# A change to a kernel

A Trainium2 kernel in raw Bass. Each change is traced through the code before it is run; then its result is given, and at the end why.

## The inputs

The reference program's inputs, by name, type and shape:

~~~text
x: float32 [3125, 128]
src: int32 [103125]
dst: int32 [103125]
edge_attr_10: float32 [103125, 10]
edge_attr_4: float32 [103125, 4]
edge_weight: float32 [103125]
node_vec1: float32 [3125, 1]
L0_gnn_W_neigh1: float32 [128, 128]
L0_gnn_b_neigh1: float32 [128]
L0_gnn_W_self1: float32 [128, 128]
L0_gnn_b_self1: float32 [128]
L0_gnn_W_neigh2: float32 [128, 128]
L0_gnn_b_neigh2: float32 [128]
L0_gnn_W_self2: float32 [128, 128]
L0_gnn_b_self2: float32 [128]
L1_gnn_W1: float32 [128, 128]
L1_gnn_b1: float32 [128]
L1_gnn_W2: float32 [128, 64]
L1_gnn_b2: float32 [64]
L1_gnn_W3: float32 [64, 128]
L1_gnn_b3: float32 [128]
L1_gnn_W4: float32 [128, 128]
L1_gnn_b4: float32 [128]
L2_gnn_W_fc1: float32 [10, 100]
L2_gnn_W_fc2: float32 [100, 128]
L2_gnn_W_sc0: float32 [32, 32]
L2_gnn_W_sc1: float32 [32, 32]
L2_gnn_W_l1_0: float32 [32, 32]
L2_gnn_W_l1_1: float32 [32, 32]
L2_gnn_W_l2_0: float32 [64, 32]
L2_gnn_W_l2_1: float32 [64, 32]
L2_gnn_W_alpha: float32 [64, 1]
L3_gnn_ip_w1: float32 [128, 256]
L3_gnn_ip_b1: float32 [256]
L3_gnn_ip_ln_w: float32 [256]
L3_gnn_ip_ln_b: float32 [256]
L3_gnn_ip_w2: float32 [256, 128]
L3_gnn_ip_b2: float32 [128]
L3_gnn_pn_w: float32 [128]
L3_gnn_pn_b: float32 [128]
L3_gnn_ta_w1: float32 [1, 128]
L3_gnn_ta_b1: float32 [128]
L3_gnn_ta_ln_w: float32 [128]
L3_gnn_ta_ln_b: float32 [128]
L3_gnn_ta_w2: float32 [128, 128]
L3_gnn_ta_b2: float32 [128]
L3_gnn_g1_w: float32 [128, 128]
L3_gnn_g1_att_src: float32 [4, 32]
L3_gnn_g1_att_dst: float32 [4, 32]
L3_gnn_g1_ew: float32 [128, 128]
L3_gnn_g1_att_edge: float32 [4, 32]
L3_gnn_g1_b: float32 [128]
L3_gnn_g2_w: float32 [128, 128]
L3_gnn_g2_att_src: float32 [4, 32]
L3_gnn_g2_att_dst: float32 [4, 32]
L3_gnn_g2_ew: float32 [128, 128]
L3_gnn_g2_att_edge: float32 [4, 32]
L3_gnn_g2_b: float32 [128]
L3_gnn_n1_w: float32 [128]
L3_gnn_n1_b: float32 [128]
L3_gnn_n2_w: float32 [128]
L3_gnn_n2_b: float32 [128]
~~~

## The kernel

This version passes the check below. Parts that the changes do not touch are left out, as marked.

~~~python
from contextlib import ExitStack
import numpy as np
import concourse.bass as bass
from concourse import mybir
F32 = mybir.dt.float32
I32 = mybir.dt.int32
BF16 = mybir.dt.bfloat16
F16 = mybir.dt.float16
F8 = mybir.dt.float8e4
U8 = mybir.dt.uint8
ALU = mybir.AluOpType
ACT = mybir.ActivationFunctionType
AX = mybir.AxisListType.X
P = 128
# ... lines 15 to 20 left out
BUCKETS = -(-N // P)
NP = BUCKETS * P
TILES = -(-E // P)
EP = TILES * P
RUN = TILES
ITEMS = TILES + BUCKETS - 1
RING = 16
TURNS = -(-ITEMS // RING)
ITEMS_RUN = TURNS * RING
IBLK = -(-ITEMS_RUN // P)
IPAD = IBLK * P
# ... lines 32 to 34 left out
ZLOOK = 42
ZCOLS = ZLOOK * ZR
ZTILES = TILES - ZCOLS
ZQUADS = ZTILES // 4
assert ZQUADS * 4 == ZTILES
TQUADS = -(-TILES // 4)
FRONT = 32
RW = D + HEADS
ZMAX_AT = (316, 292)
SEG_AFTER, PROB_AFTER, SSEG_AFTER = 8, 60, 60
BIG = 1e30
FAR = float(1 << 20)
LN_EPS = 1e-5
CHUNKS = [(c, min(c + 512, NP)) for c in range(0, NP, 512)]
SLOT = 3232
MID = NP // 2
GROUP = 4
LEAD = 2
QUADS = RING // GROUP
TW_COLS = GROUP * P
STEPS = TURNS * QUADS
EW = ITEMS_RUN * P
SPLIT = 208
EA_SPLITS = 10 * EW // P // SPLIT
# ... lines 59 to 65 stand in the diff
CW = CBLOCKS * P
assert CBLOCKS * CDIGITS >= BUCKETS
LOST = 8
CSPLIT = NP // 2
PASSES = 6
NARROW = (3, 4)
H2 = 64
COUNTS = BUCKETS * NP // 4
WEIGHTS = ["wn1", "ws1", "wn2", "ws2", "gcn0", "gcn1", "gcn2", "gcn3", "wy", "wsc", "wl2a", "wl2b",
           "walpha", "wfc2", "ipw1a", "ipw1b", "ipw2a", "ipw2b", "taw2", "gw0", "gw1", "ident"]
VECS = ["bn1", "bs1", "bn2", "bs2", "gb0", "gb1", "gb2", "gb3", "ipb1a", "ipb1b", "lnwa", "lnwb", "lnba",
        "lnbb", "ipb2", "pnw", "pnb", "tab2", "g1b", "g2b", "n1w", "n1b", "n2w", "n2b"]
def gnn_kernel(nc, io, out):
    with ExitStack() as ctx:
        def sb(name, shape, dt=F32):
            return ctx.enter_context(nc.sbuf_tensor(name, shape, dt))
        sems = {}
        def S(name):
            if name not in sems:
                sems[name] = ctx.enter_context(nc.semaphore(name))
            return sems[name]
        def dram(name, shape, dt=F32):
            return nc.dram_tensor(name, shape, dt).ap()
        ps = ctx.enter_context(nc.psum_tensor("ps", [P, 8 * 512], F32))
# ... lines 90 to 110 left out
        z = edge[:, 16 * RUN:20 * RUN]
        dloc = sb("dloc", [P, IPAD])
        srcI = sb("srcI", [P, IPAD], I32)
        src_scan = sb("src_scan", [P, RUN], I32)
        keep = sb("keep", [P, RUN])
        still = sb("still", [P, RUN])
        bk_row = sb("bk_row", [1, ITEMS_RUN], I32)
        quad_row = sb("quad_row", [1, ITEMS_RUN // GROUP], I32)
        rings = sb("rings", [P, 2 * RING * P])
        rows = rings[:, 0:RING * P]
        hot = rings[:, RING * P:2 * RING * P]
        idx_ring = sb("idx_ring", [P, RING], I32)
        node = sb("node", [P, 24 * BUCKETS])
        def nd(i, k=1):
            return node[:, i * BUCKETS:(i + k) * BUCKETS]
        nodeid, cnt, rowptr, nextptr, deg, invdeg, has, dinv = (nd(i) for i in range(8))
        a8, aeloop8 = nd(8, 8), nd(16, 8)
        nodei = sb("nodei", [P, 3 * BUCKETS], I32)
        rowsel, end_i, start_i = (nodei[:, i * BUCKETS:(i + 1) * BUCKETS] for i in range(3))
        gat = sb("gat", [P, 24 * BUCKETS])
        zmax, sseg, ploop, rs = (gat[:, 4 * i * BUCKETS:4 * (i + 1) * BUCKETS] for i in range(4))
        am = gat[:, 16 * BUCKETS:24 * BUCKETS]
        small = sb("small", [P, 48])
        spread = rings[:, 2 * RING * P - 2 * BUCKETS:2 * RING * P]
        root, rstd = spread[:, 0:BUCKETS], spread[:, BUCKETS:2 * BUCKETS]
# ... lines 136 to 141 stand in the diff
        item_f, thresh = rows[:, 0:8 * IBLK], rows[:, P:P + BUCKETS]
        item_i = sb("item_i", [P, 2 * IBLK], I32)
        thresh_i = sb("thresh_i", [P, BUCKETS - 1], I32)
        keepT = sb("keepT", [8, 2 * P])
        carry = hot[0:8, 0:P + 1]
        carry_in = sb("carry_in", [P, 8])
        rp_d = dram("rp_d", [NP + P])
        item_d = dram("item_d", [2, IPAD], I32)
        alt_tab = dram("alt_tab", [NP, D])
        nodevec_d = dram("nodevec_d", [2, NP])
        tabs = [dram(f"tab{i}", [NP, RW if i else D]) for i in range(3)]
        rows_d = dram("rows_d", [P, (FRONT + ITEMS_RUN + GROUP) * D])
        z_d = dram("z_d", [EP, 4])
        seg_d = dram("seg_d", [EP, 8])
        run8_d = dram("run8_d", [EP, 8])
        run4_d = [dram(f"run4_{i}", [EP, 4]) for i in range(4)]
        p_d = [dram(f"p_{i}", [EP, 4]) for i in range(2)]
        tw_d = dram("tw_d", [3, EW])
        ea16_d = dram("ea16_d", [30, EW], BF16)
        tw16_d = dram("tw16_d", [9, EW], BF16)
        hid_w_d = dram("hid_w_d", [3, 10, 100], BF16)
        tw1_w_d = dram("tw1_w_d", [3, 3, P], BF16)
        ae_d = dram("ae_d", [EW, 8])
        def cut(a, k):
            return a.rearrange("p (a b) -> p a b", b=k)
        deg_bc, xT, attr_bc = G[0], G[1], G[5]
        tile_row = G[2][0:1, 0:IPAD].bitcast(I32)
        parts16 = [mem[:, 4 * SLOT + i * CSPLIT:4 * SLOT + (i + 1) * CSPLIT].bitcast(BF16) for i in range(3)]
        rest = rings[:, 0:NP]
        rest_narrow = cut(rings[:, 0:BUCKETS * H2], H2)
        high_narrow, middle_narrow = (cut(parts16[0], P)[:, :, i * H2:(i + 1) * H2] for i in range(2))
        low_narrow = cut(parts16[2], P)[:, :, 0:H2]
# ... lines 174 to 178 left out
        src_hot = mem[:, 2 * SLOT:2 * SLOT + CRING * CW // 2].bitcast(BF16)
        dst_hot = hot[:, 0:CRING * P // 2].bitcast(BF16)
        packed = [mem[:, 2 * SLOT + CRING * CW // 2 + i * CW:2 * SLOT + CRING * CW // 2 + (i + 1) * CW].bitcast(I32)
                  for i in range(2)]
        times16_at = 2 * SLOT + CRING * CW // 2 + 2 * CW
        times16 = mem[:, times16_at:times16_at + CW].bitcast(I32)
# ... lines 185 to 203 left out
        ae_ring = G[2][:, IPAD + 4 * TW_COLS:IPAD + 4 * TW_COLS + RING * 8]
# ... lines 205 to 209 left out
        prob_rows = big[:, SLOT:SLOT + IBLK * 512]
        ea_ring = big[0:90, 6 * SLOT:6 * SLOT + RING * P // 2].bitcast(BF16)
        sums, scT = edge[:, 0:2 * NP], edge[:, 2 * NP:3 * NP]
        sums_from_1 = mem[:, 7 * SLOT - 256:7 * SLOT + 2 * NP]
        alphaT, convT = edge[:, 0:NP], edge[:, NP:2 * NP]
        sh_rows = edge[:, 0:IBLK * 512]
        shT = edge[:, 3 * NP:3 * NP + 4 * IPAD]
        after = 3 * NP + 4 * IPAD
# ... lines 218 to 220 left out
        slot6 = 6 * SLOT + RING * P
# ... lines 222 to 240 left out
        edgew = G[6][:, 3 * ITEMS_RUN:3 * ITEMS_RUN + 4 * D]
        z_v, run_v = (a.rearrange("p (j h) -> p j h", h=4) for a in (z, run))
        fill_v, ae_v = (a.rearrange("p (j h) -> p j h", h=8) for a in (fillw, ae))
        t_time, t_var, t_one = (G[6][:, i * ITEMS_RUN:(i + 1) * ITEMS_RUN] for i in range(3))
        LOADS = 6
        HALF = RING // 2
# ... lines 247 to 250 left out
        def z_steps(eng, parts, most):
# ... lines 252 to 259 left out
                step(0, s, parts, first=True)
            with eng.Fori(1, last + 1) as i:
                for s in range(2):
                    step(i, s, parts)
            for s in range(most):
                step(last + 1, s, [x for x in parts if x[1] > s])
        def pass_done(n):
            return n + 1 if n < 2 else 2 + len(CHUNKS) * (n - 1)
        def conv_chunk(k, c):
            return k * len(CHUNKS) + c + 1
        def norm_chunk(n, c):
            return (n - 1) * len(CHUNKS) + c + 1
        def sums_at(g, j):
            return (4 + 2 * (g % 2)) * 512 + j * 256
        def group_step(i, g, parts, first=False):
            for part, lag in parts:
                if g >= lag:
                    part(i, i * QUADS + (g - lag), g - lag)
                elif not first:
                    part(i - 1, i * QUADS + (g - lag), g - lag + QUADS)
        def tiles_in(g, slot, q):
            return GROUP * 16 * (TURNS + g * ((TQUADS - slot + 3) // 4) + q // 4 + 1)
        def tiles_out(g, slot, n):
            return 16 * (1 + g * ((TQUADS - slot + 3) // 4) + n)
# ... lines 284 to 289 stand in the diff
        ctx.enter_context(nc.allow_non_contiguous_dma(reason="small node-major arrays"))
        block = ctx.enter_context(nc.Block())
        @block.sync
        def _(sp):
            def load(dst, src, sem="loads"):
                sp.dma_start(dst, src).then_inc(S(sem), 16)
            load(big[:, 0:RUN].bitcast(I32), io["dst_ext"][0:EP].rearrange("(p j) -> p j", p=P), "scan_loads")
            load(big[:, RUN:2 * RUN].bitcast(I32), io["dst_ext"][1:EP + 1].rearrange("(p j) -> p j", p=P), "scan_loads")
            load(big[:, 2 * RUN:3 * RUN].bitcast(I32), io["dst_first"].unsqueeze(0).to_broadcast([P, TILES]), "scan_loads")
            load(W[:], io["weights"])
            load(V[:], io["vectors"])
            load(src_look, io["src_rows"].rearrange("t e -> (t e)")[ZTILES * P:EP].rearrange("(p j) -> p j", p=P))
            load(split_in[0][:, 0:100], io["wfc1"])
            load(att[:], io["att"])
            load(small[:, 16:20], io["ta_cols"])
            load(t_time, io["ew_jp"].rearrange("(p j) -> p j", p=P), "ew_in")
            load(edgew[:, 0:2 * D], io["edgew"], "ew_in")
            load(edgew[:, 2 * D:4 * D], io["att_edge"].to_broadcast([P, 2 * D]), "ew_in")
            sp.wait_ge(S("tw_prep"), 5)
            for r, row in enumerate((t_time, t_var, t_one)):
                sp.dma_start(tw_d[r].rearrange("(p j) -> p j", p=P), row).then_inc(S("tw_out"), 16)
            sp.wait_ge(S("setup"), 3)
            sp.dma_start(rp_d[0:NP].rearrange("(b p) -> p b", p=P), rowptr).then_inc(S("node_out"), 16)
            sp.dma_start(rp_d[NP:NP + P].rearrange("(p b) -> p b", p=P), small[:, 0:1]).then_inc(S("node_out"), 16)
# ... lines 314 to 318 left out
            for r in range(2):
                sp.dma_start(item_d[r].rearrange("(c p) -> p c", p=P),
                             item_i[:, r * IBLK:(r + 1) * IBLK]).then_inc(S("node_out"), 16)
            sp.wait_ge(S("node_out"), 64)
            load(bk_row[:], item_d[0:1, 0:ITEMS_RUN], "item_in")
            load(first_tiles, item_d[1:2, 0:ITEMS_RUN], "item_in")
# ... lines 325 to 377 left out
            load(tile_row, item_d[1:2, :], "item_in")
            sp.wait_ge(S("item_in"), 48)
# ... lines 380 to 382 left out
            def feature_step(i, g):
                def features(u, n, at):
                    sp.dma_start(ea_ring[:, u * P:(u + n) * P], ea16_d[:, bass.ds(at, n * P)].unsqueeze(1)
                                 .to_broadcast([30, 3, n * P])).then_inc(S(f"load_in{g}"), 16)
                first = sp.value_load(quad_tile[0:1, bass.ds(i * QUADS + g, 1)], min_val=0, max_val=TILES)
                with sp.If(first > 0):
                    hold(sp, S("hid_ps"), i * QUADS + (g + 1))
                    features(g * GROUP, GROUP, first * P)
                    sp.sem_inc(S(f"load_in{g}"), 16 * (GROUP - 1))
                with sp.Else():
                    hold(sp, S("hid_ps"), i * QUADS + (g + 1))
                    for j in range(GROUP):
                        t = sp.value_load(tile_row[0:1, bass.ds(i * RING + g * GROUP + j, 1)], min_val=0,
                                          max_val=TILES - 1)
                        features(g * GROUP + j, 1, t * P + P)
            def edge_turn(i, last=False):
                for g in range(QUADS):
                    if g + LEAD < QUADS:
                        feature_step(i, g + LEAD)
                    elif not last:
                        feature_step(i + 1, g + LEAD - QUADS)
                    sp.wait_ge(S("tw1"), i * QUADS + (g + 1))
                    sp.dma_start(tw_ring[:, g % 2 * TW_COLS:(g % 2 + 1) * TW_COLS],
                                 tw16_d[:, bass.ds(i * (QUADS * TW_COLS) + g * TW_COLS, TW_COLS)].unsqueeze(1)
                                 .to_broadcast([9, 3, TW_COLS])).then_inc(S(f"tw_in{g % 2}"), 16)
            def store_terms(i, n):
                sp.wait_ge(S("tw_copied"), n)
                sp.dma_start(ae_d[bass.ds(i * (RING * P), RING * P), :].rearrange("(p j) h -> p (j h)", p=P),
# ... lines 411 to 414 left out
            with sp.Fori(1, TURNS - 1) as i:
                edge_turn(i)
                store_terms(i - 1, i * QUADS + 3)
            edge_turn(TURNS - 1, last=True)
            store_terms(TURNS - 2, STEPS - QUADS + 3)
# ... lines 420 to 431 left out
            def spill(slot, q):
                sp.dma_start(rows_d[:, bass.ds(q * (GROUP * D) + FRONT * D, GROUP * D)].rearrange("p (t f) -> p t f", f=D),
                             tile_ring[slot][:, :, 0:D]).then_inc(S(f"tile_out{slot}"), 16)
            def spill_terms(slot, q):
                sp.dma_start(z_d[bass.ds(q * (GROUP * P), GROUP * P), :].rearrange("(t e) h -> e t h", e=P),
# ... lines 437 to 466 left out
        def _(pool):
# ... lines 468 to 471 left out
            pool.iota(item_f[:, 0:IBLK], [[P, IBLK]], base=0, channel_multiplier=1,
# ... lines 473 to 475 left out
            def gather(dst, table, index, sem):
                pool.indirect_dma_start(dst, None, table, bass.IndirectOffsetOnAxis(index, 0)).then_inc(S(sem), 16)
            pool.wait_ge(S("setup"), 2)
            for b in range(BUCKETS):
                gather(G[2][:, b * P:(b + 1) * P].bitcast(I32), io["dst_rows"], rowsel[:, b:b + 1], "ptr_rows")
            pool.wait_ge(S("setup"), 6)
            for c in range(IBLK):
                ix = item_i[:, IBLK + c:IBLK + c + 1]
                gather(G[3][:, c * P:(c + 1) * P].bitcast(I32), io["dst_rows"], ix, "item_rows")
                gather(G[4][:, c * P:(c + 1) * P].bitcast(I32), io["src_rows"], ix, "item_rows")
# ... lines 486 to 503 left out
            def gather_pass(n, table, pre=""):
                with pool.Fori(0, TURNS) as i:
                    for u in range(RING):
                        if u % HALF == 0:
                            hold(pool, S(pre + "idx_ready"), i * 2 + (2 * n * TURNS + u // HALF + 1))
                        gather(rows[:, u * P:(u + 1) * P], table, idx_ring[:, u:u + 1], f"{pre}row_in{u // GROUP}")
            def node_gather(dst, table, sem, width):
                for b in range(BUCKETS):
                    gather(dst[:, b * width:(b + 1) * width], table, end_i[:, b:b + 1], sem)
# ... lines 513 to 522 left out
            for c in range(IBLK):
                gather(sh_rows[:, c * 512:(c + 1) * 512], io["ea4_rows"], item_i[:, IBLK + c:IBLK + c + 1], "sh_rows")
            pool.wait_ge(S("table_out"), 16)
            for u in range(ITEMS_RUN):
                k = u // GROUP
                if u % GROUP == 0 and k >= QUADS:
                    pool.wait_ge(S("msg"), k - QUADS + 3)
                gather(rows[:, u % RING * P:(u % RING + 1) * P], tabs[0], srcI[:, u:u + 1], f"row_in{k % QUADS}")
# ... lines 531 to 541 left out
            for g in range(2):
# ... lines 543 to 554 left out
                for b in range(BUCKETS):
                    pool.indirect_dma_start(
                        seg_d, bass.IndirectOffsetOnAxis(start_i[:, b:b + 1], 0), am[:, b * 8:(b + 1) * 8], None,
# ... lines 558 to 561 left out
                for c in range(IBLK):
                    gather(prob_rows[:, c * 512:(c + 1) * 512], p_d[g].rearrange("(t e) h -> t (e h)", e=P),
                           item_i[:, IBLK + c:IBLK + c + 1], "prob_rows")
# ... lines 565 to 570 left out
        def _(pe):
# ... lines 572 to 580 left out
            def item_turn(x, sem):
                for c in range(IBLK):
# ... lines 583 to 616 left out
            def gather_pass(n):
                clear()
                with pe.Fori(0, TURNS) as i:
                    for u in range(RING):
                        b = pe.value_load(bk_row[0:1, bass.ds(i * RING + u, 1)], min_val=0, max_val=BUCKETS - 1)
                        if u % GROUP == 0:
                            pe.wait_ge(S(f"alt_row_in{u // GROUP}"), i * (16 * GROUP) + 16 * GROUP * (n * TURNS + 1))
                        pe.wait_ge(S("alt_item_ready"), i * RING + (n * ITEMS_RUN + u + 1))
                        pe.matmul(ps[:, bass.ds(b * P, P)], rows[:, u * P:(u + 1) * P], hot[:, u * P:(u + 1) * P],
                                  start=False, stop=False, skip_group_check=True).then_inc(S("alt_item_done"), 1)
            def weighted_pass(m):
                clear()
                with pe.Fori(0, TURNS) as i:
                    for g in range(QUADS):
                        one_bucket = pe.value_load(quad_row[0:1, bass.ds(i * QUADS + g, 1)], min_val=0, max_val=BUCKETS)
                        def product(place, u):
                            return pe.matmul(ps[:, bass.ds(place, P)], hot[:, u * P:(u + 1) * P],
                                             rows[:, u * P:(u + 1) * P], start=False, stop=False, skip_group_check=True)
                        with pe.If(one_bucket > 0):
                            pe.wait_ge(S("item_ready"), i * QUADS + (m * TURNS * QUADS + g + 1))
                            for u in range(g * GROUP, (g + 1) * GROUP):
                                last = product(one_bucket * P, u)
                            last.then_inc(S("item_done"), GROUP)
                        with pe.Else():
                            pe.wait_ge(S("item_ready"), i * QUADS + (m * TURNS * QUADS + g + 1))
                            for u in range(g * GROUP, (g + 1) * GROUP):
                                b = pe.value_load(bk_row[0:1, bass.ds(i * RING + u, 1)], min_val=0, max_val=BUCKETS - 1)
                                product(b * P + P, u).then_inc(S("item_done"), 1)
            def count_edges():
                for k in range(CBLOCKS):
                    pe.matmul(packed_sum[:, k * P:(k + 1) * P], zeros[:], zeros[:], start=True, stop=False,
                              skip_group_check=True)
# ... lines 649 to 659 stand in the diff
                                             src_hot[:, c * CW + k * P:c * CW + (k + 1) * P],
                                             dst_hot[:, c * P:(c + 1) * P], start=False, stop=False,
                                             skip_group_check=True)
                        last.then_inc(S("count_done"), 1)
            def sum_rows(n, alt, finish):
                def product(part, k, a, b):
                    pe.matmul(ps[:, a:b], parts16[part][:, k * P:(k + 1) * P], counts[:, k, a:b],
                              start=(part == 0 and k == 0), stop=False, skip_group_check=True)
                with pe.If(alt > 0):
                    pe.wait_ge(S("y"), pass_done(n))
                    gather_pass(n)
                    for c in range(len(CHUNKS)):
                        finish(c)
                with pe.Else():
                    if n in NARROW:
                        pe.wait_ge(S("high_part"), pass_done(n))
                        pe.wait_ge(S("middle_part"), n + 1)
                        for k in range(BUCKETS):
                            for a, b in CHUNKS:
                                product(0, k, a, b)
                        pe.wait_ge(S("low_part"), n + 1)
                        for c, (a, b) in enumerate(CHUNKS):
                            for k in range(BUCKETS):
                                half = k % 2 * H2
                                pe.matmul(ps[half:half + H2, a:b], parts16[2][:, k * P:k * P + H2], counts[:, k, a:b],
# ... lines 685 to 697 left out
            pe.sem_inc(S("item_done"), RING)
            pe.sem_inc(S("alt_item_done"), RING)
            pe.sem_inc(S("count_done"), CRING)
# ... lines 701 to 710 left out
            for k in range(2):
                for c in range(IBLK):
# ... lines 713 to 716 left out
            pe.wait_ge(S("item_in"), 32)
# ... lines 718 to 779 left out
            pe.wait_ge(S("sh_rows"), 16 * IBLK)
# ... lines 781 to 795 left out
            def by_dest(i, k, g):
                one_bucket = pe.value_load(quad_row[0:1, bass.ds(k, 1)], min_val=0, max_val=BUCKETS)
                pe.wait_ge(S("msg"), k + 3)
                pe.wait_ge(S("summed"), k * GROUP + GROUP)
                def products(together):
                    for j in range(GROUP):
                        o, u = sums_at(g, 0 if together else j), g * GROUP + j
                        m = ((g % 2) * GROUP + j) * 256
                        last = pe.matmul(ps[:, o:o + 256], hot[:, u * P:(u + 1) * P], msg_ring[:, m:m + 256],
# ... lines 805 to 811 left out
            def tw_first(i, k, g, begin=False):
                pe.wait_ge(S(f"tw_in{g % 2}"), i * (16 * QUADS // 2) + 16 * (g // 2 + 1))
# ... lines 814 to 834 left out
            pe.sem_inc(S("hid_ps"), QUADS)
# ... lines 836 to 842 left out
            for g in range(QUADS):
                group_step(0, g, parts, first=True)
            parts[1] = (tw_first, 0)
            with pe.Fori(1, TURNS) as i:
                for g in range(QUADS):
# ... lines 848 to 851 left out
            for half in range(2):
                pe.wait_ge(S("sums"), half + 1)
                for b in range(BUCKETS):
                    last = pe.transpose(ps[:, b * P:(b + 1) * P], sums[:, (2 * b + half) * P:(2 * b + half + 1) * P], ident)
# ... lines 856 to 897 left out
            for g in range(2):
# ... lines 899 to 914 left out
                pe.wait_ge(S("prob_rows"), 16 * IBLK * (g + 1))
# ... lines 916 to 931 left out
        def _(act):
# ... lines 933 to 949 left out
            act.sem_inc(S("count_zeroed"), 1)
# ... lines 951 to 965 left out
            for b in range(BUCKETS):
                if b < BUCKETS - 1:
                    last_item = act.value_load(thresh_i[0:1, b:b + 1], min_val=0, max_val=ITEMS)
                    hold(act, S("count_done"), last_item + (CRING + 1))
                else:
                    act.wait_ge(S("count_done"), ITEMS_RUN + CRING)
                nc.scalar.copy(packed[b % 2], packed_sum).then_inc(S("count_copied"), 1)
                act.wait_ge(S("count_copied"), 4 * b + 1)
                nc.scalar.activation(packed_sum, packed_sum, ACT.Copy, scale=0.0).then_inc(S("count_zeroed"), 1)
                unpack(b)
            alt = alt_flag(act)
            def high(n, a, b, done):
                act.wait_ge(S("y"), done)
                if n in NARROW:
                    nc.scalar.copy(high_narrow[:, a // P:b // P, :],
                                   cut(G[2][:, a:b], P)[:, :, 0:H2]).then_inc(S("high_part"), 1)
# ... lines 982 to 1024 left out
            def silu(i, k, g):
                act.wait_ge(S("hid_ps"), k + QUADS + 1)
# ... lines 1027 to 1030 left out
            def copy_w(i, k, g):
                hold(act, S("w_ps"), k + 3)
                hold(act, S("msg"), k + 1)
                for j in range(GROUP):
                    src = ps[:, 512 + j * P:512 + (j + 1) * P]
                    dst = w_ring[:, ((g % 2) * GROUP + j) * P:((g % 2) * GROUP + j + 1) * P]
                    nc.scalar.activation(dst[:, 0:2 * MUL], src[:, 0:2 * MUL], ACT.Copy,
                                         scale=shT[:, bass.ds(k * (4 * GROUP) + 4 * j, 1)])
                a, b = (cut(t, P)[:, :, 2 * MUL:P] for t in (w_ring[:, (g % 2) * 512:(g % 2 + 1) * 512],
# ... lines 1040 to 1049 left out
            for g in range(QUADS):
                group_step(0, g, parts, first=True)
            with act.Fori(1, TURNS) as i:
                for g in range(QUADS):
# ... lines 1054 to 1062 left out
            for g in range(2):
# ... lines 1064 to 1099 left out
                def load_rows(i, q, tiles_done):
                    for slot in range(4):
                        hold(act, S(f"tile_out{slot}"), tiles_done(slot))
                    k = i * QUADS + q
                    one_bucket = act.value_load(quad_row[0:1, bass.ds(k, 1)], min_val=0, max_val=BUCKETS)
                    with act.If(one_bucket > 0):
                        hold(act, S("item_done"), k * GROUP + (g * ITEMS_RUN + GROUP))
                        act.dma_start(rows[:, q * GROUP * P:(q + 1) * GROUP * P],
                                      rows_d[:, bass.ds((k * GROUP + (FRONT + 1) - one_bucket) * D, GROUP * D)]
                                      ).then_inc(S(f"load_in{q}"), 16)
                        act.sem_inc(S(f"load_in{q}"), 48)
                    with act.Else():
                        hold(act, S("item_done"), k * GROUP + (g * ITEMS_RUN + GROUP))
                        for j in range(GROUP):
                            u = q * GROUP + j
                            b = act.value_load(bk_row[0:1, bass.ds(i * RING + u, 1)], min_val=0, max_val=BUCKETS - 1)
                            act.dma_start(rows[:, u * P:(u + 1) * P],
                                          rows_d[:, bass.ds((i * RING + (u + FRONT) - b) * D, D)]
                                          ).then_inc(S(f"load_in{q}"), 16)
                with act.Fori(0, TQUADS // 4) as i:
                    for q in range(QUADS):
                        load_rows(i, q, lambda slot: i * 16 + tiles_out(g, slot, 1 if slot <= q else 0))
                for i in range(TQUADS // 4, TURNS):
                    for q in range(QUADS):
                        load_rows(i, q, lambda slot: tiles_out(g, slot, (min(i * QUADS + q, TQUADS - 1) - slot) // 4 + 1))
# ... lines 1125 to 1133 left out
        def _(dve):
            vec = nc.vector
            count = [0]
            def link(ins):
                count[0] += 1
                ins.then_inc(S("dve_link"), 1)
                dve.wait_ge(S("dve_link"), count[0])
# ... lines 1141 to 1149 left out
            link(vec.tensor_copy(big[:, SLOT:SLOT + 3 * RUN], big[:, 0:3 * RUN].bitcast(I32)))
# ... lines 1151 to 1158 left out
            for b in range(BUCKETS):
                link(vec.tensor_scalar(hot[:, 0:RUN], first, nodeid[:, b:b + 1], None, ALU.is_lt, ALU.add,
# ... lines 1161 to 1178 left out
            vec.tensor_reduce(attw[:], cut(edgew[:, 0:2 * D], C), AX, ALU.add).then_inc(S("tw_prep"), 1)
# ... lines 1180 to 1187 left out
            link(vec.tensor_copy(G[3], G[2].bitcast(I32)))
            link(vec.tensor_tensor(cut(G[3], P), cut(G[3], P), wide(nodeid, P), ALU.is_lt))
            link(vec.tensor_reduce(deg, cut(G[3], P), AX, ALU.add))
# ... lines 1191 to 1195 left out
            link(vec.tensor_scalar(invdeg, deg, 1.0, None, ALU.max))
            link(vec.reciprocal(invdeg, invdeg))
            link(vec.tensor_scalar(has, deg, 1.0, None, ALU.min))
            link(vec.tensor_scalar(cnt, nextptr, 1.0, 0.0, ALU.subtract, ALU.max))
            link(vec.tensor_copy(end_i, cnt))
            link(vec.tensor_scalar(cnt, has, 1.0, -FAR, ALU.subtract, ALU.mult))
            link(vec.tensor_tensor(cnt, cnt, rowptr, ALU.add))
            link(vec.tensor_copy(start_i, cnt))
            dve.wait_ge(S("sqrt_deg"), 1)
            vec.reciprocal(dinv, dinv).then_inc(S("setup"), 1)
            th = thresh[:, 0:BUCKETS - 1]
            link(vec.tensor_copy(thresh_i[:], th))
            link(vec.tensor_scalar(thresh_i[:], thresh_i[:], 7, None, ALU.arith_shift_right))
            link(vec.tensor_copy(th, thresh_i[:]))
            link(vec.tensor_tensor(th, th, iota[:, 0:BUCKETS - 1], ALU.add))
            link(vec.tensor_copy(thresh_i[:], th))
            item_n, item_b, item_t, item_off = (item_f[:, i * IBLK:(i + 1) * IBLK] for i in range(4))
            past = cut(hot[:, 0:IBLK * (BUCKETS - 1)], BUCKETS - 1)
            link(vec.tensor_tensor(past, th.unsqueeze(1).to_broadcast([P, IBLK, BUCKETS - 1]),
                                   wide(item_n, BUCKETS - 1), ALU.is_lt))
            link(vec.tensor_reduce(item_b, past, AX, ALU.add))
            link(vec.tensor_tensor(item_t, item_n, item_b, ALU.subtract))
            link(vec.tensor_scalar(item_t, item_t, float(TILES - 1), None, ALU.min))
            link(vec.tensor_copy(item_i[:, 0:IBLK], item_b))
# ... lines 1220 to 1225 stand in the diff
            vec.tensor_tensor(cut(G[3][:, 0:IPAD], P), cut(G[3][:, 0:IPAD], P), wide(item_off, P),
                              ALU.subtract).then_inc(S("setup"), 1)
            dve.wait_ge(S("setup"), 7)
            dve.sem_inc(S("setup"), 1)
            dve.wait_ge(S("itemsT"), 1)
            vec.tensor_copy(dloc[:], ps[:, 0:IPAD])
            vec.tensor_copy(src_f, ps[:, 1024:1024 + IPAD])
            vec.tensor_copy(srcI[:], ps[:, 1024:1024 + IPAD]).then_inc(S("setup"), 1)
            dve.wait_ge(S("setup"), 9)
            dve.wait_ge(S("iotas"), 4)
            vec.tensor_copy(node_iota16, node_iota)
            vec.tensor_scalar(src_weight, src_f, float(CW), float(CBASE - 1), ALU.is_ge, ALU.mult)
            link(vec.tensor_scalar(src_col, src_f, float(CW), None, ALU.is_ge))
            for k in range(2, CDIGITS):
                vec.tensor_scalar(src_tmp, src_f, float(k * CW), float(CBASE ** k - CBASE ** (k - 1)), ALU.is_ge, ALU.mult)
                link(vec.scalar_tensor_tensor(src_col, src_f, float(k * CW), src_col, ALU.is_ge, ALU.add))
                link(vec.scalar_tensor_tensor(src_weight, src_weight, float(k == 2), src_tmp, ALU.add, ALU.add))
            link(vec.scalar_tensor_tensor(src_col, src_col, -float(CW), src_f, ALU.mult, ALU.add))
            with dve.Fori(0, TURNS) as i:
                for u in range(RING):
                    c = u % CRING
                    dve.wait_ge(S("count_done"), i * RING + (u + 1))
                    vec.tensor_scalar(src_hot[:, c * CW:(c + 1) * CW], node_iota16,
                                      src_col[:, bass.ds(i * RING + u, 1)], None, ALU.is_equal)
                    vec.tensor_scalar(dst_hot[:, c * P:(c + 1) * P], node_iota16[:, 0:P],
                                      dloc[:, bass.ds(i * RING + u, 1)], src_weight[:, bass.ds(i * RING + u, 1)],
# ... lines 1252 to 1257 left out
            def item_columns(dst, n):
                vec.tensor_copy(dst.rearrange("p (c k h) -> p c h k", c=IBLK, h=4),
                                ps[:, 0:4 * IPAD].rearrange("p (c h k) -> p c h k", c=IBLK, h=4)).then_inc(S("columns"), 1)
                dve.wait_ge(S("columns"), n)
            dve.wait_ge(S("item_in"), 32)
            buckets_f, same = rows[0:1, 0:ITEMS_RUN], hot[0:1, 0:ITEMS_RUN // GROUP]
            first_b, last_b = (cut(buckets_f, GROUP)[:, :, j] for j in (0, GROUP - 1))
            link(vec.tensor_copy(buckets_f, bk_row[:]))
# ... lines 1266 to 1277 left out
            def indices(i, u, pre=""):
                vec.tensor_copy(idx_ring[:, u:u + HALF],
                                srcI[:, bass.ds(i * RING + u, HALF)]).then_inc(S(pre + "idx_ready"), 1)
            def one_hot(i, u):
                return vec.tensor_scalar(hot[:, u * P:(u + 1) * P], iota[:], dloc[:, bass.ds(i * RING + u, 1)], None,
                                         ALU.is_equal)
            def passed(m):
                dve.wait_ge(S("item_done"), RING + (m + 1) * ITEMS_RUN)
            def sum_rows(n):
                with dve.If(alt > 0):
                    dve.wait_ge(S("high_part"), pass_done(n))
                    with dve.Fori(0, TURNS) as i:
                        for u in range(RING):
                            if u % HALF == 0:
                                hold(dve, S("alt_item_done"), i * RING + (n * ITEMS_RUN + u + HALF))
                                indices(i, u, "alt_")
                            one_hot(i, u).then_inc(S("alt_item_ready"), 1)
                with dve.Else():
                    dve.wait_ge(S("high_part"), pass_done(n))
                    if n in NARROW:
                        vec.tensor_tensor(rest_narrow, cut(G[2], P)[:, :, 0:H2], high_narrow,
# ... lines 1299 to 1305 left out
            def group_heads(k, g):
                return vec.tensor_tensor(cut(hot[:, g * GROUP * P:(g + 1) * GROUP * P], P),
                                         iota[:].unsqueeze(1).to_broadcast([P, GROUP, P]),
                                         wide(dloc[:, bass.ds(k * GROUP, GROUP)], P), ALU.is_equal)
            def weighted_pass(n, m):
                def heads(i, k, g):
                    if g % 2 == 0:
                        hold(dve, S("item_done"), i * RING + (m * ITEMS_RUN + g * GROUP + HALF))
                    group_heads(k, g)
                def weigh(i, k, g):
                    group = rows[:, g * GROUP * P:(g + 1) * GROUP * P]
                    dve.wait_ge(S(f"load_in{g}"), i * (16 * GROUP) + 16 * GROUP * (n * TURNS + 1))
                    vec.tensor_tensor(cut(group, C), cut(group, C), wide(pT[:, bass.ds(k * (4 * GROUP), 4 * GROUP)], C),
                                      ALU.mult).then_inc(S("item_ready"), 1)
                parts = [(heads, 0), (weigh, 2)]
                for g in range(QUADS):
                    group_step(0, g, parts, first=True)
                with dve.Fori(1, TURNS) as i:
                    for g in range(QUADS):
# ... lines 1325 to 1355 left out
            def conv_rows(k, c):
                a, b = CHUNKS[c]
                dve.wait_ge(S("y_ps"), pass_done(1 + k) + c + 1)
                vec.tensor_tensor(cut(G[2][:, a:b], P), cut(ps[:, a:b], P), wide(dinv[:, a // P:b // P], P),
# ... lines 1360 to 1387 left out
            link(vec.memset(sums, 0.0))
            def messages(i, k, g, between=lambda j: None):
                row = cut(rows[:, g * GROUP * P:(g + 1) * GROUP * P], P)
                y0, y1 = row[:, :, 0:MUL], row[:, :, MUL:P].rearrange("p j (c u) -> p j c u", u=MUL)
                wt = cut(w_ring[:, (g % 2) * 512:(g % 2 + 1) * 512], P)
                w00, w10, w11, w01 = (wt[:, :, a * MUL:(a + 1) * MUL] for a in range(4))
                msg = cut(msg_ring[:, (g % 2) * GROUP * 256:(g % 2 + 1) * GROUP * 256], 256)
                m00, m11 = msg[:, :, 0:MUL], msg[:, :, MUL:2 * MUL]
                m01, m10 = (msg[:, :, a:a + 3 * MUL].rearrange("p j (c u) -> p j c u", u=MUL) for a in (64, 160))
                t01 = cut(mul_tmp[:, 0:GROUP * MUL], MUL)
                dot = mul_tmp[:, GROUP * MUL:GROUP * 4 * MUL]
                d = cut(dot_sum, MUL)
                sh = cut(shT[:, bass.ds(k * (4 * GROUP), 4 * GROUP)], 4)
                sh1 = sh[:, :, 1:4].unsqueeze(3).to_broadcast([P, GROUP, 3, MUL])
                def vectors(a):
                    return a.unsqueeze(2).to_broadcast([P, GROUP, 3, MUL])
                dve.wait_ge(S(f"row_in{g}"), i * (16 * GROUP) + 16 * GROUP)
                vec.tensor_tensor(dot.rearrange("p (j c u) -> p j c u", c=3, u=MUL), y1, sh1,
                                  ALU.mult).then_inc(S("prod"), 1)
                between(0)
                dve.wait_ge(S("w_copied"), k + 3)
                dve.wait_ge(S("msg"), k + 2)
                vec.tensor_tensor(t01, w01, y0, ALU.mult).then_inc(S("prod"), 1)
                between(1)
                dve.wait_ge(S("sums_ps"), k + 1)
                vec.tensor_tensor(m00, y0, w00, ALU.mult)
                dve.wait_ge(S("prod"), k * 3 + 1)
                vec.tensor_reduce(d, dot.rearrange("p (j c u) -> p j u c", c=3, u=MUL), AX,
                                  ALU.add).then_inc(S("prod"), 1)
                between(2)
                vec.tensor_tensor(m10, y1, vectors(w10), ALU.mult)
                between(3)
                dve.wait_ge(S("prod"), k * 3 + 2)
                vec.tensor_tensor(m01, vectors(t01), sh1, ALU.mult)
                dve.wait_ge(S("prod"), k * 3 + 3)
                vec.tensor_tensor(m11, d, w11, ALU.mult).then_inc(S("msg"), 1)
            def add_together(k, g, one_bucket):
                dve.wait_ge(S("sums_ps"), k + 3)
# ... lines 1426 to 1434 stand in the diff
            def add_up(i, k, g):
                one_bucket = dve.value_load(quad_row[0:1, bass.ds(k, 1)], min_val=0, max_val=BUCKETS)
# ... lines 1437 to 1451 stand in the diff
                dve.wait_ge(S("tw1"), k + 3)
                dve.wait_ge(S("tw2"), k + 1)
                vec.tensor_scalar(tw_act[:, g % 2 * TW_COLS:(g % 2 + 1) * TW_COLS], tw1_ps, 0.0, None,
                                  ALU.max).then_inc(S("tw_relu"), 1)
            def tw_copy(i, k, g):
                dve.wait_ge(S("tw3"), k + 3)
                if g == 0:
                    dve.wait_ge(S("ae_out"), i * 16 + 16)
                vec.tensor_copy(ae_ring[:, g * GROUP * 8:(g + 1) * GROUP * 8],
                                tw1_ps[:, 0:GROUP * 8]).then_inc(S("tw_copied"), 1)
            dve.sem_inc(S("msg"), 2)
            dve.sem_inc(S("summed"), 2 * GROUP)
            dve.sem_inc(S("tw_copied"), 3)
            parts = [(tw_copy, 3), (tw_relu, 0), (messages, 2), (add_up, 4), (heads, 0)]
            full = [(tw_copy, 3), (tw_relu, 0), (messages_and_sums, 2), (heads, 0)]
            for g in range(QUADS):
                group_step(0, g, parts if g < 4 else full, first=True)
            with dve.Fori(1, TURNS) as i:
                for g in range(QUADS):
                    group_step(i, g, full)
            for g in range(4):
                group_step(TURNS, g, [x for x in parts if x[1] > g])
            dve.wait_ge(S("summed"), ITEMS_RUN + 2 * GROUP)
            dve.sem_inc(S("sums"), 1)
            dve.wait_ge(S("sumsT"), 1)
            dve.wait_ge(S("ae_out"), 16 * (TURNS + 1))
            vec.tensor_tensor(G[2], acc, deg_bc, ALU.mult).then_inc(S("sums"), 1)
# ... lines 1479 to 1490 left out
            def across(dst, k, penal, op0, op1, init):
# ... lines 1492 to 1494 left out
                vec.tensor_copy(small[:, 32:32 + k], dst[:, RUN - 1, 0:k]).then_inc(S("scan_last"), 1)
# ... lines 1496 to 1500 left out
                for h in range(k):
                    last = vec.scalar_tensor_tensor(dst[:, :, h], pen_still if penal else still[:],
                                                    carry_in[:, h:h + 1], dst[:, :, h], op0, op1)
# ... lines 1504 to 1511 left out
            def zhots(i, k, s, g):
                dve.wait_ge(S("zhot_ps"), k + (ZLOOK * g + 1))
                for j in range(ZR):
                    last = vec.tensor_scalar(zhot[:, (s * ZR + j) * P:(s * ZR + j + 1) * P], iota16,
                                             src_low[:, bass.ds(k * ZR + j, 1)], None, ALU.is_equal)
                last.then_inc(S("zhot"), 1)
            def select(i, k, s, g):
                n = k + ZLOOK * g
                vec.tensor_tensor(cut(zmask, BUCKETS), iota[:, 0:BUCKETS].unsqueeze(1).to_broadcast([P, ZR, BUCKETS]),
                                  wide(src_high[:, bass.ds(k * ZR, ZR)], BUCKETS),
# ... lines 1522 to 1524 left out
                for a in range(0, ZR, 5):
                    b = min(a + 5, ZR)
                    last = vec.tensor_tensor(cut(zprod[:, a * 100:b * 100], 4), cut(z_candidates(a, b), 4),
# ... lines 1528 to 1531 left out
                vec.tensor_reduce(cut(zsum, 4), zprod.rearrange("p (j s h) -> p j h s", j=ZR, h=4), AX,
                                  ALU.add).then_inc(S("z_sum"), 1)
                hold(dve, S("z_sum"), n + 1)
                vec.tensor_copy(z[:, bass.ds(k * (ZR * 4), ZR * 4)], zsum).then_inc(S("z_taken"), 1)
            def find_sources(g, asrc):
                dve.wait_ge(S("table_rows"), 2 + g)
                link(vec.tensor_scalar(src_low.bitcast(I32), src_look, 7, None, ALU.arith_shift_right))
                link(vec.tensor_copy(src_high, src_low.bitcast(I32)))
                link(vec.tensor_copy(src_low, src_look))
                link(vec.scalar_tensor_tensor(src_low, src_high, -float(P), src_low, ALU.mult, ALU.add))
                rest_v = cut(zrest, 4)
                parts = [ztab[:, i * 100:(i + 1) * 100] for i in range(3)]
                link(vec.tensor_copy(cut(parts[0], 4), asrc))
                link(vec.tensor_tensor(rest_v, asrc, cut(parts[0], 4), ALU.subtract))
# ... lines 1546 to 1563 left out
            for g in range(2):
                a8v, loop8 = cut(a8, 8), cut(aeloop8, 8)
# ... lines 1566 to 1581 left out
                zm, pl, sg, amv = cut(zmax, 4), cut(ploop, 4), cut(sseg, 4), cut(am, 8)
                link(vec.tensor_scalar(cnt, has, 1.0, BIG, ALU.subtract, ALU.mult))
                if g == 0:
                    dve.wait_ge(S("aeloop_rows"), 16 * BUCKETS)
                    link(vec.tensor_tensor(cut(aeloop8, 8), cut(aeloop8, 8), wide(invdeg, 8), ALU.mult))
                    link(vec.tensor_tensor(cut(aeloop8, 8), cut(aeloop8, 8), wide(has, 8), ALU.mult))
# ... lines 1588 to 1623 left out
                link(vec.tensor_tensor(cut(G[2], C), cut(G[4], C), wide(ploop, C), ALU.mult))
                link(vec.tensor_tensor(G[2], G[2], acc1, ALU.add))
                vec.tensor_tensor(cut(G[2], C), cut(G[2], C), wide(rs, C), ALU.mult).then_inc(S("gat_rows"), 1)
# ... lines 1627 to 1639 left out
def layouts(x):
# ... lines 1641 to 1644 left out
    dst = np.full(EP + 1, NP, np.int32)
    dst[0] = -1
    dst[1:E + 1] = x["dst"]
# ... lines 1648 to 1662 left out
        at, to = (wl2a, 2 * MUL + MUL * c) if c < 2 else (wl2b, 0)
# ... lines 1664 to 1691 left out
    for g in range(2):
        for j, name in enumerate(("src", "dst")):
            for h in range(HEADS):
                att[h * C:(h + 1) * C, 8 * g + 4 * j + h] = x[f"L3_gnn_g{g + 1}_att_{name}"][h]
    return {
        "xT": pad(x["x"], NP, D).T,
        "dst_ext": dst, "dst_rows": dst[1:].reshape(TILES, P), "dst_first": dst[1::P],
# ... lines 1699 to 1701 left out
        "ew_jp": pad(x["edge_weight"], EW).reshape(TURNS, P, RING).transpose(0, 2, 1).reshape(-1),
# ... lines 1703 to 1722 left out
~~~

## The check

Each version is built for the chip and then run in the instruction-level simulator with its race detector on. The run must end, and the outputs must be finite and agree with the reference within bounds. A version can fail by a data race, a semaphore race, a deadlock, NaN or inf, wrong values, a read of memory that it has not written, or a refusal by the build. The simulator fills memory that was never written with NaN and refuses most reads of bytes that still belong to an earlier tile. The race detector takes semaphore waits and drains, with what follows from them, as order. Queue order serves between TensorE's matmuls and transposes, except in the row-tile case below; on another engine it does not order a compute instruction's write after an earlier compute instruction's read, whatever the distance. It also counts as data races, when nothing orders them, two engines on one PSUM bank and 32-partition quadrant, reads included; two matmuls from different row tiles of one tiling mode into one bank and quadrant; and two Pool instructions in which different Q7 cores both read or both write the same 16 partitions, the cores being counted from each operand's start partition. A wait on an engine's compute instruction covers its earlier compute instructions. Most reads of SBUF or PSUM bytes last written under another tensor's name are refused, padding included.

## Change 1, to the kernel above

~~~diff
--- before.py
+++ after.py
@@ -59,7 +59,7 @@
 TW_SPLITS = 3 * EW // P // SPLIT
 assert EA_SPLITS * SPLIT * P == 10 * EW and TW_SPLITS * SPLIT * P == 3 * EW
 assert EW >= EP
-CRING = 4
+CRING = 8
 CBLOCKS = 5
 CDIGITS = 5
 CBASE = 16
@@ -136,6 +136,7 @@
         var_ps = ps[:, 8 * 512 - BUCKETS:8 * 512]
         over = gat[:, 0:BUCKETS + 1]
         quad_tile = gat[0:1, 4 * BUCKETS:4 * BUCKETS + ITEMS_RUN // GROUP].bitcast(I32)
+        quad_word = gat[0:1, 4 * BUCKETS + ITEMS_RUN // GROUP:4 * BUCKETS + 2 * (ITEMS_RUN // GROUP)].bitcast(I32)
         first_tiles = rings[0:1, 2 * IPAD - ITEMS_RUN:2 * IPAD].bitcast(I32)
         acc1 = ps[:, P:NP + P]
         flag = sb("flag", [1, 1], I32)
@@ -284,6 +285,9 @@
         def hold(eng, sem, val):
             eng.wait_ge(sem, val)
             eng.sem_inc(S("holds"), 1)
+        def quad_buckets(eng, k):
+            word = eng.value_load(quad_word[0:1, bass.ds(k, 1)], min_val=0, max_val=(1 << 5 * GROUP) - 1)
+            return [((word >> 5 * (GROUP - 1 - j)) & 31).with_bounds(min_val=1, max_val=BUCKETS) for j in range(GROUP)]
         def alt_flag(eng):
             eng.wait_ge(S("flag"), 1)
             return eng.value_load(flag[0:1, 0:1], min_val=0, max_val=1)
@@ -649,11 +653,9 @@
                 with pe.Fori(0, TURNS) as i:
                     for u in range(RING):
                         c = u % CRING
-                        if c == 0:
-                            _, buckets = nc.values_load_multi_w_load_instructions(
-                                bk_row[0:1, bass.ds(i * RING + u, CRING)], engines=(mybir.EngineType.PE,), min_val=0,
-                                max_val=BUCKETS - 1)
-                        pe.wait_ge(S("count_zeroed"), buckets[c] + 1)
+                        if u % GROUP == 0:
+                            buckets_from_1 = quad_buckets(pe, i * QUADS + u // GROUP)
+                        pe.wait_ge(S("count_zeroed"), buckets_from_1[u % GROUP])
                         pe.wait_ge(S("count_ready"), i * RING + (u + 1))
                         for k in range(CBLOCKS):
                             last = pe.matmul(packed_sum[:, k * P:(k + 1) * P],
@@ -1220,6 +1222,14 @@
             vec.tensor_copy(item_i[:, IBLK:2 * IBLK], item_t).then_inc(S("setup"), 1)
             link(vec.tensor_scalar(item_off, item_n, float(ITEMS - 1), FAR, ALU.is_gt, ALU.mult))
             link(vec.scalar_tensor_tensor(item_off, item_b, float(P), item_off, ALU.mult, ALU.add))
+            dve.wait_ge(S("item_in"), 16)
+            numbers = cut(rows[0:1, 2 * P:2 * P + ITEMS_RUN], GROUP)
+            word = hot[0:1, 0:ITEMS_RUN // GROUP]
+            link(vec.tensor_scalar(rows[0:1, 2 * P:2 * P + ITEMS_RUN], bk_row[:], 1.0, None, ALU.add))
+            link(vec.scalar_tensor_tensor(word, numbers[:, :, 0], 32.0, numbers[:, :, 1], ALU.mult, ALU.add))
+            link(vec.scalar_tensor_tensor(word, word, 32.0, numbers[:, :, 2], ALU.mult, ALU.add))
+            link(vec.scalar_tensor_tensor(word, word, 32.0, numbers[:, :, 3], ALU.mult, ALU.add))
+            link(vec.tensor_copy(quad_word, word))
             dve.wait_ge(S("item_rows"), 16 * 2 * IBLK)
             link(vec.tensor_copy(G[3][:, 0:IPAD], G[3][:, 0:IPAD].bitcast(I32)))
             link(vec.tensor_copy(G[4][:, 0:IPAD], G[4][:, 0:IPAD].bitcast(I32)))
@@ -1426,9 +1436,8 @@
                 dve.wait_ge(S("summed"), k * GROUP + 2 * GROUP)
                 dst, o = sums_from_1[:, bass.ds(one_bucket * 256, 256)], sums_at(g, 0)
                 vec.tensor_tensor(dst, dst, ps[:, o:o + 256], ALU.add).then_inc(S("summed"), GROUP)
-            def add_tile(k, g, j):
-                b = dve.value_load(bk_row[0:1, bass.ds(k * GROUP + j, 1)], min_val=0, max_val=BUCKETS - 1)
-                dst, o = sums[:, bass.ds(b * 256, 256)], sums_at(g, j)
+            def add_tile(k, g, j, bucket_from_1):
+                dst, o = sums_from_1[:, bass.ds(bucket_from_1 * 256, 256)], sums_at(g, j)
                 dve.wait_ge(S("sums_ps"), k + 3)
                 dve.wait_ge(S("summed"), k * GROUP + (j + 2 * GROUP))
                 vec.tensor_tensor(dst, dst, ps[:, o:o + 256], ALU.add).then_inc(S("summed"), 1)
@@ -1437,15 +1446,17 @@
                 with dve.If(one_bucket > 0):
                     add_together(k, g, one_bucket)
                 with dve.Else():
+                    buckets_from_1 = quad_buckets(dve, k)
                     for j in range(GROUP):
-                        add_tile(k, g, j)
+                        add_tile(k, g, j, buckets_from_1[j])
             def messages_and_sums(i, k, g):
                 one_bucket = dve.value_load(quad_row[0:1, bass.ds(k - 2, 1)], min_val=0, max_val=BUCKETS)
                 with dve.If(one_bucket > 0):
                     messages(i, k, g)
                     add_together(k - 2, g, one_bucket)
                 with dve.Else():
-                    messages(i, k, g, between=lambda j: add_tile(k - 2, g, j))
+                    buckets_from_1 = quad_buckets(dve, k - 2)
+                    messages(i, k, g, between=lambda j: add_tile(k - 2, g, j, buckets_from_1[j]))
             def heads(i, k, g):
                 group_heads(k, g)
             def tw_relu(i, k, g):
~~~

### Trace

1. Hunks in order.
 - `CRING = 4` becomes 8: `src_hot`, `dst_hot`, `packed`, `times16`, the `count_done` offsets.
 - `quad_word`: a new int32 view on partition 0 of `gat`.
 - `quad_buckets`: loads one word and cuts four 5-bit fields.
 - `count_edges` (PE): bucket numbers come from `quad_word` instead of `bk_row`.
 - DVE set-up: a wait `item_in` >= 16, then five instructions that use `rows[0:1, 256:...]`, `hot[0:1, ...]` and `quad_word`.
 - `add_tile`, `add_up`, `messages_and_sums`: the bucket comes as an argument; the destination moves to `sums_from_1`.

2. Sizes. `zprod[:, a * 100:...]` cut by 4 suggests BUCKETS = 25, so NP = 3200. `EA_SPLITS * SPLIT * P == 10 * EW` with `SPLIT = 208` makes 10*ITEMS_RUN a multiple of 208, and ITEMS_RUN is a multiple of 16; the smallest fit is 208. With 208 items that would be TURNS = 13, IBLK = 2, IPAD = 256, 52 quads. The lines that set N and E are left out; 208 is assumed below and 416 is tried where it matters.

3. CRING = 8. CW = 5*128 = 640. `src_hot` takes 8*640/2 = 2560 columns from 2*SLOT = 6464, ending at 9024. `packed` takes 1280, to 10304; `times16` takes 640, to 10944. Slot 3 begins at 9696 and slot 4 at 12928. Earlier the set ended at 9664, inside slot 2. Does the spill into slot 3 hit live data? G[3] appears to be slot 3, and its item rows are consumed by the transposes that `itemsT` covers before the count starts. `parts16` starts at 4*SLOT, clear. Where `src_f`, `src_col` and `src_weight` lie is in left-out lines, so an overlap is neither shown nor excluded. `dst_hot` takes 512 columns of `hot`, within 2048.

4. Ring counts. PE starts with `pe.sem_inc(S("count_done"), CRING)` = 8. DVE at item 0 waits for 1, at item 7 for 8: all pass. Item 8 waits for 9, so item 0 is done before slot 0 is rewritten. Item 207 waits for 208, so 200 items are done, the last being item 199, which held slot 7. ACT's `last_item + (CRING + 1)` and `ITEMS_RUN + CRING` = 216 follow the same offset. This closes.

5. `quad_buckets`. Four bucket numbers from 1 to 25 fit 5 bits each; the word stays below 2^20, exact in the fp32 arithmetic the Vector page of the Trainium skill describes (exact below 2^24). Order: number 0 is multiplied by 32 three times, so j = 0 is shifted by 15 and j = 3 by 0, which agrees with `5 * (GROUP - 1 - j)`. The old wait was `buckets[c] + 1`; the new value is already bucket+1. The destination `sums[:, b*256]` becomes `sums_from_1[:, (b+1)*256]`, and `sums_from_1` starts 256 columns before 7*SLOT. `add_together` uses it with bucket+1 as well, so the addresses agree.

6. `quad_word` placement: columns 100+52 = 152 to 204 of `gat`, partition 0. `quad_tile` is 100 to 152, adjacent and disjoint. `over` is 0 to 26. `sseg` is 100 to 200 and `ploop` begins at 200; those appear in the attention section, after the sums. PE's first read in `count_edges` comes before its `count_ready` wait. Is the word written by then? PE makes the item transposes from G[3], whose last DVE write gives a `setup` increment after the linked `quad_word` copy; the matching PE wait is in left-out lines, but that transposition cannot correctly precede it.

7. The new DVE wait. SP issues
 `load(bk_row[:], item_d[0:1, 0:ITEMS_RUN], "item_in")`
 `load(first_tiles, item_d[1:2, 0:ITEMS_RUN], "item_in")`
 back to back, with no wait between. Each adds 16 to `item_in`. Which increments can bring `item_in` to 16? The first load alone, the second alone, or some of the engines of each. The DMA page of the Trainium skill states that completion is not in issue order and that two DMAs in flight on one semaphore let a partial wait pass before the first has fully landed. The old waits printed for DVE and PE are 32, the full sum of both, which no mixture can fake. The new 16 is met by different increments. `tensor_scalar(rows[...], bk_row[:], 1.0, ...)` right after it can therefore read `bk_row` before its data has landed. No other wait printed on DVE before it names `item_in` or follows from the load. This is a fault on every schedule, since nothing orders the two loads' increments.

8. The scratch. `rows` is `rings[:, 0:2048]`. `numbers` is `rows[0:1, 256:464]`. `first_tiles` is `rings[0:1, 2*IPAD-ITEMS_RUN:2*IPAD]` = columns 304 to 512. Columns 304 to 463 are shared. With 416 items, IPAD = 512, `first_tiles` is 608 to 1024 and `numbers` 256 to 672: still shared. Is the DMA into `first_tiles` ordered before the DVE write? Only `item_in` >= 32 would do that, and that wait stands later. So there is also an unordered write against write. If the DMA lands first, the list of first tiles would hold bucket numbers+1. The later code places `buckets_f` at 0 to 208, clear of 304; the new scratch is not.

9. `word = hot[0:1, 0:52]`: `past` lies there, but its reduction is linked before. The five new instructions are linked, so same-engine reads after writes are ordered. `item_f` (0 to 16) and `thresh` (128 to 153) are clear of 256. No cycle arises: the `item_d` stores need `item_i`, which DVE writes before the new wait.

10. Weighing. Two faults sit at one place: the wait for 16 on a semaphore fed by two loads in flight, and the overwrite of `first_tiles`. The wait is executed before any of the instructions behind it, so the ambiguous semaphore should be met first; the overlap of columns 304 to 463 comes one instruction later as a data race. The forecast is a failure, reported as a semaphore race, with a data race as the next candidate.

Verdict before the run: it fails with a semaphore race (chance of passing: 4 in 100).

### Result

The version failed with a semaphore race.

~~~text
SemaphoreRace: DVE (I-25722) waits for semaphore $108 item_in >= 16, which can be met by SP (I-78) (incremented it to 16) and also by SP (I-79) (incremented it to 32): on hardware the wait may pass after either.
~~~

## Why change 1 failed

Another version passed the same check. Against the failing version:

~~~diff
--- before.py
+++ after.py
@@ -1222,10 +1222,10 @@
             vec.tensor_copy(item_i[:, IBLK:2 * IBLK], item_t).then_inc(S("setup"), 1)
             link(vec.tensor_scalar(item_off, item_n, float(ITEMS - 1), FAR, ALU.is_gt, ALU.mult))
             link(vec.scalar_tensor_tensor(item_off, item_b, float(P), item_off, ALU.mult, ALU.add))
-            dve.wait_ge(S("item_in"), 16)
-            numbers = cut(rows[0:1, 2 * P:2 * P + ITEMS_RUN], GROUP)
+            dve.wait_ge(S("item_in"), 32)
+            numbers = cut(rows[0:1, 8 * IBLK:8 * IBLK + ITEMS_RUN], GROUP)
             word = hot[0:1, 0:ITEMS_RUN // GROUP]
-            link(vec.tensor_scalar(rows[0:1, 2 * P:2 * P + ITEMS_RUN], bk_row[:], 1.0, None, ALU.add))
+            link(vec.tensor_scalar(rows[0:1, 8 * IBLK:8 * IBLK + ITEMS_RUN], bk_row[:], 1.0, None, ALU.add))
             link(vec.scalar_tensor_tensor(word, numbers[:, :, 0], 32.0, numbers[:, :, 1], ALU.mult, ALU.add))
             link(vec.scalar_tensor_tensor(word, word, 32.0, numbers[:, :, 2], ALU.mult, ALU.add))
             link(vec.scalar_tensor_tensor(word, word, 32.0, numbers[:, :, 3], ALU.mult, ALU.add))
~~~

SP issues two loads back to back on one semaphore: `load(bk_row[:], item_d[0:1, 0:ITEMS_RUN], "item_in")` and `load(first_tiles, item_d[1:2, 0:ITEMS_RUN], "item_in")`. Each adds 16, and nothing makes SP wait between them. The added `dve.wait_ge(S("item_in"), 16)` asks for half of the sum 32. The message names both ways to meet it: I-78 brings `item_in` to 16 and I-79 to 32, likely the two loads in that order.

The rule stands in the message and on the Trainium skill's DMA page: completion is not in issue order, and with two DMAs in flight on one semaphore, early increments of the second can fill the count of the first. The `tensor_scalar` that follows reads `bk_row[:]`, so it could read bytes that have not landed.

The repair's `dve.wait_ge(S("item_in"), 32)` needs both full increments, which cures the fault. The move of `numbers` to `8 * IBLK` cures a second one: at `2 * P` the scratch overlapped `first_tiles`, which the second load writes.

A chip could be harmed: the skill page reports stale data measured on trn2 for this pattern, and a stale `bk_row` would give wrong bucket numbers. This kernel on a chip: not run. In the passing kernel the printed DVE and PE waits for these loads ask for 32.

The trace in hindsight. The forecast was right, by the real cause. Step 7 decided it: two loads, no wait between, a wait for 16 out of 32. The numbers recount: with 208 items `first_tiles` is columns 304 to 512 and the old scratch 256 to 464, so 304 to 463 are shared.

That overlap, step 8's second fault, was not reported, since the run stopped at the semaphore. The passing version lacks it: its scratch is, with 208 items, columns 16 to 224, and it waits for 32 first.

Steps 3 and 6 rested on left-out lines (the place of `src_f`, the PE wait), and step 2 took the smallest item count that fits the `SPLIT` assert. The passing run settles that the larger ring and `quad_word` survive the check.

To carry over. When a change adds an earlier wait on a semaphore fed by several DMAs in flight, compare its value with the sum of all increments issued by then; a part of that sum names no particular load, unless every increment left out is ordered after the wait or after the increments that it counts. Check also that new scratch avoids the destinations of those loads.
